# Causal latent attention with rotary embedding, then a routed-expert layer

A Trainium2 kernel in raw Bass, and a series of changes to it. Each change is traced through the code, then its result is given.

The kernel runs a prologue, an attention phase and an expert phase, each a block in which every engine has its own instruction stream and semaphores alone order the streams. In attention, steps -7 to 67 cover four pairs of batches with sixteen heads each: PE projects latents, forms transposed scores in `ST` and multiplies probabilities by values, scalar exponentiates, gpsimd adds halves and cuts the diagonal, and DVE applies the rotation and adds results into `xres`. Group latents enter through the two-slot `stk`, per-head operands through the five-slot `KQ`, and the PSUM bank `M` is shared by several products guarded by `m_free`. For each pair `xres` is loaded from `out`, receives the output projection and is stored again. The expert phase then runs 38 tiles of sorted tokens and adds their results into `out` by indirect transfers once `mixed_out` reaches 80.

## The inputs

The reference program's inputs, by name, type and shape:

~~~text
L0_attn_x: float32 [8, 512, 128]
L0_attn_c_attn_w: float32 [384, 128]
L0_attn_c_attn_b: float32 [384]
L0_attn_q2l_w: float32 [32, 8]
L0_attn_q2l_b: float32 [32]
L0_attn_kv2l_w: float32 [32, 8]
L0_attn_kv2l_b: float32 [32]
L0_attn_l2o_w: float32 [8, 32]
L0_attn_l2o_b: float32 [8]
L0_attn_wqk_w: float32 [32, 32]
L0_attn_wqk_b: float32 [32]
L0_attn_cproj_w: float32 [128, 128]
L0_attn_cproj_b: float32 [128]
L0_ffn_router_w: float32 [7, 128]
L0_ffn_routing_bias: float32 [7]
L0_ffn_sw1: float32 [352, 128]
L0_ffn_sw2: float32 [128, 352]
L0_ffn_sw3: float32 [352, 128]
L0_ffn_ew1: float32 [7, 352, 128]
L0_ffn_ew2: float32 [7, 128, 352]
L0_ffn_ew3: float32 [7, 352, 128]
~~~

## The kernel

This version passes the check below. Parts that the changes do not touch are left out, as marked.

~~~python
import numpy as np
import concourse.bass as bass
from concourse import mybir
from contextlib import ExitStack
F32 = mybir.dt.float32
F32R = mybir.dt.float32r
BF16 = mybir.dt.bfloat16
I32 = mybir.dt.int32
U32 = mybir.dt.uint32
ALU = mybir.AluOpType
ACT = mybir.ActivationFunctionType
AX = mybir.AxisListType
B, T, C = 8, 512, 128
H = 16
HD = C // H
L = 32
I = 352
E = 7
P = 128
N = B * T
NT = N // P
HG = P // L
G_PER_PAIR = H // HG
PAIRS = B // 2
PT = 2 * T
QT = T // P
STEPS = PAIRS * H
GROUPS = STEPS // HG
SLOTS = 5
SBANKS = 3
KROWS = 3 * L
SROWS = KROWS + 2
VW = HD + 1
VB = H + 2
PW = [T - P * j for j in range(QT)]
PCOLS = T + P
IC = [P, P, I - 2 * P]
TC = 512
TT = TC // P
CHUNKS = N // TC
CW = C + 2
YRING = 4
ETILES = NT + E - 1
ETABLE = ETILES + 2
MASKED = -3.0e38
SCALE = float(L) ** -0.5
FIRST, LAST = -7, STEPS + 4
KH, KL, QH, QL = range(4)
XRING = 4
ORDER = list(range(XRING, CHUNKS)) + list(range(XRING))
# ... lines 51 to 56 left out
EARLY, EARLY_W = columns(ident=P, wvr=VB * HD)
FOLD, FOLD_W = columns(oproj=G_PER_PAIR * C, kvT=G_PER_PAIR * C, cprojT=C, cproj_b=C, cbv=C, out_b=1, kvb=1,
                       router_b=E, rank=E, tri=P, ones=P, thresh=NT, tileno=ETABLE, ids=NT)
SHARED, SHARED_W = columns(wq1=2 * C, b1=2, w13s=2 * I, w2s=3 * C)
LATE, LATE_W = columns(cosr=T, sinr=T, mask=T, wqk=P, wqk_b=1, lat_b=4)
# ... lines 62 to 67 left out
def key_tile(b, slot):
    return slot if b == 0 else QT - 1 - slot
def prob_at(b, j):
    return (j if b == 0 else QT - 1 - j), (0 if 2 * PW[j] < PCOLS else PCOLS - PW[j])
def shape_constants():
# ... lines 73 to 82 left out
    return {
# ... lines 84 to 87 left out
        "cosr": np.tile(cos, (HG, 1)).astype(np.float32),
        "sinr": np.tile(sin * sign, (HG, 1)).astype(np.float32),
# ... lines 90 to 95 left out
def build(nc, d, out):
    ctx = ExitStack()
    with ctx:
        def keep(name, shape, dt):
            return ctx.enter_context(nc.sbuf_tensor(name, shape, dt))
        def sem(name):
            return ctx.enter_context(nc.semaphore(name))
        bank = [ctx.enter_context(nc.psum_tensor(f"bank{i}", [P, 512], F32)) for i in range(8)]
        latent = nc.dram_tensor("latent", [2, 2, C, N], F32, kind="Internal").ap()
        sorted_x = nc.dram_tensor("sorted_x", [ETABLE * P, CW], F32, kind="Internal").ap()
# ... lines 106 to 112 left out
        with attn_stack:
            def sb(name, shape, dt):
                return attn_stack.enter_context(nc.sbuf_tensor(name, shape, dt))
# ... lines 116 to 123 left out
def prologue(nc, d, bank, sem, early, tile_expert, const_row, wout, wl2, v_all, late, stk, dkq, latent, sorted_x, out):
    tmp = ExitStack()
    with tmp:
        def sb(name, shape, dt):
            return tmp.enter_context(nc.sbuf_tensor(name, shape, dt))
# ... lines 129 to 212 left out
        VG = 3
        HALVES = (range(NT // 2, NT), range(NT // 2))
        VGROUPS = [list(ts[k:k + VG]) for ts in HALVES for k in range(0, len(ts), VG)]
        def groups_of(s):
            return [j for j, ts in enumerate(VGROUPS) if ts[-1] // TT == ORDER[s]]
        PIECES = [(k, f, ab) for k in (1, 0) for f in range(2) for ab in range(2)]
        PROJECT = {(3, 2): 0, (4, 1): 1, (4, 2): 2, (5, 1): 3, (5, 2): 4, (6, 0): 5, (6, 1): 6, (6, 2): 7}
        XT, VBK, HB, QB, SY, FB = bank[0:2], bank[2:4], bank[0:4], bank[4:6], bank[6], bank[7]
        X3 = d["x"].rearrange("(t p) c -> p t c", p=P)
        with nc.Block() as block:
            @block.sync
            def _(sp):
                for s, i in enumerate(ORDER):
                    if s >= XRING:
                        sp.wait_ge(xn_ready, TT * (s - XRING + 1))
                        sp.wait_ge(stats_ready, s - XRING + 1)
                    sp.dma_start(x[:, i % XRING, :, :], X3[:, TT * i:TT * (i + 1), :]).then_inc(x_in[i], 16)
                    if s == XRING - 1:
                        sp.dma_start(shared[:], d["shared"]).then_inc(shared_in, 16)
                sp.dma_start(wl2_raw[:], d["wl2"]).then_inc(wl2_in, 16)
                sp.dma_start(late[:], d["late"]).then_inc(late_in, 16)
                def store_base(c):
                    sp.wait_ge(so_added, c + 1)
                    sp.dma_start(out[TC * c:TC * (c + 1), :].rearrange("(t p) c -> p t c", p=P),
                                 x[:, c % XRING, :, :]).then_inc(base_out[c % XRING], 16)
                def reload(c):
                    sp.wait_ge(base_out[c % XRING], 16)
                    sp.dma_start(x[:, c % XRING, :, :], X3[:, TT * c:TT * (c + 1), :]).then_inc(x_again[c % XRING], 16)
                for c in range(CHUNKS):
                    cols = slice(TC * c, TC * (c + 1))
                    sp.wait_ge(qk_high, 2 * c + 2)
                    sp.wait_ge(qk_low, 2 * c + 2)
                    if c == 2:
                        sp.wait_ge(latent_out, 64)
                    for hl, tile in enumerate((qkH, qkL)):
                        sp.dma_start(latent[hl, :, :, cols].rearrange("k c n -> c k n"), tile[:].bitcast(F32)
                                     ).then_inc(latent_out, 16)
                    if c == 2:
                        for G in range(2):
                            for r, hl in enumerate((0, 0, 1)):
                                sp.dma_start(stk[L * r:L * (r + 1), G, :, :].bitcast(F32),
                                             latent[hl, :, L * G:L * (G + 1), 0:PT].rearrange("k i n -> i k n")
                                             ).then_inc(stk_set, 16)
                    if c:
                        store_base(c - 1)
                    if 2 <= c < 2 + XRING:
                        reload(c - 2 + XRING)
                store_base(CHUNKS - 1)
                sp.wait_ge(latent_out, 32 * CHUNKS)
                for i in range(XRING):
                    sp.wait_ge(base_out[i], 32)
                sp.wait_ge(late_in, 16)
                sp.wait_ge(stk_set, 96)
            @block.gpsimd
            def _(pool):
                nc.gpsimd.memset(v_all[:, :, :, HD], 1.0).then_inc(v_clear, 1)
                pool.dma_start(pad[:], d["pad"]).then_inc(pad_in, 16)
                pool.wait_ge(fold_in, 16)
                nc.gpsimd.tensor_copy(xn[:, :, C + 1], ids).then_inc(ids_set, 1)
                pool.wait_ge(pad_in, 16)
                for i in range(ETABLE // 4):
                    pool.dma_start(sorted_x[4 * P * i:4 * P * (i + 1), :].rearrange("(p a) c -> p a c", p=P),
                                   pad[:]).then_inc(pad_out, 16)
                pool.wait_ge(ws_high, 1)
                nc.gpsimd.tensor_tensor(w13sL[:], w13s, w13sH[:].bitcast(F32), ALU.subtract).then_inc(ws_low, 1)
                def scatter(count):
                    for _ in range(count):
                        t = next(tiles)
                        pool.indirect_dma_start(sorted_x, bass.IndirectOffsetOnAxis(pos[:, t:t + 1], 0), xn[:, t, :],
                                                None).then_inc(row_sorted, 16)
                def add_halves(t1, t2, f, used, added):
                    half = slice(T * f, T * (f + 1))
                    pool.wait_ge(fb_used, used)
                    nc.gpsimd.tensor_tensor(t1[:, half], t1[:, half], t2[:, half], ALU.add).then_inc(added, 1)
                def low_half(kind, full, high, f, ready, low):
                    half = slice(T * f, T * (f + 1))
                    pool.wait_ge(ready, f + 1)
                    nc.gpsimd.tensor_tensor(dkq[:, kind, 0, half], full[:, half], dkq[:, high, 0, half].bitcast(F32),
                                            ALU.subtract).then_inc(low, 1)
                tiles = iter(range(NT))
                pool.wait_ge(pos_ready, 1)
                pool.wait_ge(weights_set, 1)
                pool.wait_ge(ids_set, 1)
                pool.wait_ge(pad_out, 16 * (ETABLE // 4))
                scatter(14)
                add_halves(tk1, tk2, 0, 2, k0_added)
                scatter(2)
                add_halves(tk1, tk2, 1, 4, k0_added)
                scatter(3)
                add_halves(tq1, tq2, 0, 6, q0_added)
                low_half(KL, tk1, KH, 0, k0_high, k0_low)
                scatter(3)
                add_halves(tq1, tq2, 1, 8, q0_added)
                low_half(KL, tk1, KH, 1, k0_high, k0_low)
                scatter(5)
                low_half(QL, tq2, QH, 0, q0_full, q0_low)
                scatter(5)
                low_half(QL, tq2, QH, 1, q0_full, q0_low)
                pool.wait_ge(row_sorted, 16 * NT)
                pool.wait_ge(k0_low, 2)
                pool.wait_ge(q0_low, 2)
            @block.scalar
            def _(act):
# ... lines 316 to 369 left out
                def key_high(f):
                    half = slice(T * f, T * (f + 1))
                    act.wait_ge(k0_added, f + 1)
                    nc.scalar.copy(dkq[:, KH, 0, half], tk1[:, half]).then_inc(k0_high, 1)
                def query_high(f):
                    half = slice(T * f, T * (f + 1))
# ... lines 376 to 400 left out
            def _(pe):
# ... lines 402 to 440 left out
                FOLDS = {0: fold_bias, 2: fold_out, 3: fold_const}
# ... lines 442 to 450 left out
                def split_product(out_, wH, wL, aH, aL):
                    nc.tensor.matmul(out_, wH, aH, start=True, stop=False)
                    nc.tensor.matmul(out_, wH, aL, start=False, stop=False)
                    return nc.tensor.matmul(out_, wL, aH, start=False, stop=True)
# ... lines 455 to 528 left out
            def _(dve):
# ... lines 530 to 557 left out
                def fold_out():
                    dve.wait_ge(wout_ready, 1)
                    nc.vector.tensor_copy(wout[:], FB[:, 2 * C:3 * C]).then_inc(wout_copied, 1)
                def fold_const():
                    dve.wait_ge(const_ready, 1)
                    nc.vector.tensor_tensor(const_row[:], FB[:, 3 * C:4 * C], cproj_b, ALU.add
                                            ).then_inc(const_copied, 1)
                FOLDS = {1: fold_heads, 3: fold_bias, 5: fold_out, 6: fold_const}
# ... lines 566 to 730 left out
def attention(nc, d, bank, sem, sb, early, late, wout, wl2, v_all, stk, dkq, w13, w13_in, mixed_out, latent, out):
    KQ = sb("KQ", [P, 2, SLOTS, PT], F32R)
# ... lines 733 to 748 left out
    S = bank[0:SBANKS]
    ST = bank[SBANKS:SBANKS + 2]
    Y, PA, M = bank[5], bank[6], bank[7]
    MXT = M[0:2 * QT, 0:P]
    y_clear, ones_set = sem("y_clear"), sem("ones_set")
    stk_in = [sem(f"stk_in{i}") for i in range(2)]
    pa_ready, pa_used = sem("pa_ready"), sem("pa_used")
    k_added, q_added, kh_ready, kl_ready = sem("k_added"), sem("q_added"), sem("kh_ready"), sem("kl_ready")
    wq_ready, qh_ready, qf_ready, ql_ready = sem("wq_ready"), sem("qh_ready"), sem("qf_ready"), sem("ql_ready")
# ... lines 758 to 762 left out
    y_copied, z_ready, rz_ready, z_used = sem("y_copied"), sem("z_ready"), sem("rz_ready"), sem("z_used")
    ynT_ready, ynT_copied, out_ready, o_added = sem("ynT_ready"), sem("ynT_copied"), sem("out_ready"), sem("o_added")
    xres_in = sem("xres_in")
    def chunk(n):
        k = n - FIRST
        return 1 + k // HG, k % HG
    def live(G):
        return 1 <= G < GROUPS
    def latent_product(n):
        if n % 2 == 0 and (n + 8) % HG == 0 and live((n + 8) // HG):
            return (n + 8) // HG, 0
        if n % 2 == 0 and (n + 6) % HG == 0 and live((n + 6) // HG):
            return (n + 6) // HG, 1
        return None, None
    def turn_part(n):
        pair, part = (n - 20) // H, (n - 20) % H
        return (pair, part // 2) if 0 <= pair < PAIRS - 1 and part in (0, 2) else (None, None)
    def out_part(n):
        return turn_part(n - 1)
    def row_sums(n):
        pair = (n - 5) // 2
        return pair if n % 2 == 1 and 0 <= pair < STEPS // 2 else None
    def values_of(n):
        pair = n // 2 - 1
        return pair if 0 <= pair < STEPS // 2 else None
    with nc.Block() as block:
        @block.sync
        def _(sp):
            def load_latents(G, r):
                pair, g = G // G_PER_PAIR, G % G_PER_PAIR
                if G >= 3 and r == 0:
                    sp.wait_ge(pa_ready, 8 * (G - 2))
                sp.dma_start(stk[L * r:L * (r + 1), G % 2, :, :].bitcast(F32),
                             latent[(0, 0, 1)[r], :, L * g:L * (g + 1), PT * pair:PT * (pair + 1)
                                    ].rearrange("k i n -> i k n")).then_inc(stk_in[G % 2], 16)
            for n in range(FIRST, LAST):
                G, part = chunk(n)
                m = n + 1
                if 0 <= m < STEPS:
                    sp.wait_ge(mxT_copied, m + 1)
                    for hl in range(2):
                        sp.dma_start(KQ[KROWS + hl:KROWS + hl + 1, 1, m % SLOTS, :].bitcast(F32),
                                     mxT[:, m % 2, hl, :].bitcast(F32)).then_inc(mx_in[m % 2], 16)
                m = n + 4
                if 0 <= m < STEPS:
                    g, h, slot = m // HG, m % HG, m % SLOTS
                    if h == 0 and g:
                        sp.wait_ge(kl_ready, 2 * g)
                        sp.wait_ge(qh_ready, 2 * g)
                        sp.wait_ge(ql_ready, 2 * g)
                    if m >= SLOTS:
                        sp.wait_ge(st_ready, 8 * (m - SLOTS) + 8)
                    rows = slice(L * h, L * (h + 1))
                    for r, parts in enumerate((slice(KH, QH + 1, 2), slice(KH, QL + 1, 3), slice(KL, QH + 1))):
                        sp.dma_start(KQ[L * r:L * (r + 1), :, slot, :].bitcast(F32),
                                     dkq[rows, parts, g % 2, :].bitcast(F32)).then_inc(filled[slot], 16)
                if part < 3 and live(G + 1):
                    load_latents(G + 1, part)
                if n % H == 8 and 0 <= n - H < STEPS:
                    pair = n // H - 1
                    sp.wait_ge(o_added, 2 * pair + 2)
                    sp.dma_start(out[PT * pair:PT * (pair + 1), :].rearrange("(t p) c -> p t c", p=P),
                                 xres[:]).then_inc(mixed_out, 16)
                if n % H == 9 and 0 <= n < STEPS:
                    pair = n // H
                    if pair:
                        sp.wait_ge(mixed_out, 16 * pair)
                    sp.dma_start(xres[:], out[PT * pair:PT * (pair + 1), :].rearrange("(t p) c -> p t c", p=P)
                                 ).then_inc(xres_in, 16)
            for m in range(STEPS - HG, STEPS):
                sp.wait_ge(filled[m % SLOTS], 48 * (m // SLOTS + 1))
            sp.dma_start(w13, d["w13"]).then_inc(w13_in, 16)
            for half in range(2):
                sp.wait_ge(o_added, 2 * (PAIRS - 1) + half + 1)
                rows = slice(PT * (PAIRS - 1) + T * half, PT * (PAIRS - 1) + T * (half + 1))
                sp.dma_start(out[rows, :].rearrange("(t p) c -> p t c", p=P),
                             xres[:, QT * half:QT * (half + 1), :]).then_inc(mixed_out, 16)
        @block.gpsimd
        def _(pool):
            nc.gpsimd.memset(KQ[KROWS:P, 0, :, :].bitcast(F32), -1.0).then_inc(ones_set, 1)
            pool.wait_ge(ones_set, 1)
            def add_k(G, f):
                half = slice(T * f, T * (f + 1))
                pool.wait_ge(pa_used, 8 * (G - 1) + 2 * f + 2)
                nc.gpsimd.tensor_tensor(tk1[:, half], tk1[:, half], tk2[:, half], ALU.add).then_inc(k_added, 1)
            def add_q(G, f):
                half = slice(T * f, T * (f + 1))
                pool.wait_ge(pa_used, 8 * (G - 1) + 4 + 2 * f + 2)
                nc.gpsimd.tensor_tensor(tq1[:, half], tq1[:, half], tq2[:, half], ALU.add).then_inc(q_added, 1)
            def low_k(G, f):
                half = slice(T * f, T * (f + 1))
                pool.wait_ge(kh_ready, 2 * (G - 1) + f + 1)
                nc.gpsimd.tensor_tensor(dkq[:, KL, G % 2, half], tk1[:, half], dkq[:, KH, G % 2, half].bitcast(F32),
                                        ALU.subtract).then_inc(kl_ready, 1)
            def low_q(G, f):
                half = slice(T * f, T * (f + 1))
                pool.wait_ge(qf_ready, 2 * (G - 1) + f + 1)
                nc.gpsimd.tensor_tensor(dkq[:, QL, G % 2, half], tq2[:, half], dkq[:, QH, G % 2, half].bitcast(F32),
                                        ALU.subtract).then_inc(ql_ready, 1)
            WORK = {(0, -1): (add_q, 1, 1), (0, 1): (low_k, 1, 1), (1, 1): (add_k, 0, 0), (1, 2): (low_q, 1, 0),
                    (2, -1): (low_q, 1, 1), (2, 0): (add_k, 0, 1), (3, -1): (add_q, 0, 0), (3, 2): (low_k, 0, 0)}
            def work(n, slot):
                G, part = chunk(n)
                if (part, slot) in WORK:
                    op, back, f = WORK[part, slot]
                    if live(G - back):
                        op(G - back, f)
            for n in range(FIRST, LAST):
                work(n, -1)
                for slot in range(QT):
                    if 0 <= n < STEPS:
                        pool.wait_ge(exp_done, 8 * n + 2 * slot + 2)
                        step = min(PW[slot], PCOLS - PW[slot])
                        diag = prob[:, n % 4, slot, 0:2 * step].rearrange("p (b k) -> p b k", b=2)[:, :, 0:P]
                        nc.gpsimd.affine_select(out=diag, in_=diag, compare_op=ALU.is_ge, fill=0.0, base=0,
                                                pattern=[[0, 2], [1, P]], channel_multiplier=-1
                                                ).then_inc(cut_done, 1)
                    work(n, slot)
        @block.scalar
        def _(act):
            def high_k(G, f):
                half = slice(T * f, T * (f + 1))
                act.wait_ge(k_added, 2 * (G - 1) + f + 1)
                if G >= 2 and f == 0:
                    for m in range(HG * (G - 2), HG * (G - 1)):
                        act.wait_ge(filled[m % SLOTS], 48 * (m // SLOTS + 1))
                nc.scalar.copy(dkq[:, KH, G % 2, half], tk1[:, half]).then_inc(kh_ready, 1)
            for n in range(FIRST, LAST):
                G, part = chunk(n)
                wG, wf = latent_product(n)
                for i in range(8):
                    if 0 <= n < STEPS:
                        if i == 0 and n >= 4:
                            act.wait_ge(pv_done, n // 2 - 1)
                        b = i % 2
                        j = key_tile(b, i // 2)
                        cell, at = prob_at(b, j)
                        act.wait_ge(st_ready, 8 * n + i + 1)
                        lo, q0 = P * j, min(P * j, T - 2 * P)
                        nc.scalar.activation(prob[:, n % 4, cell, at:at + PW[j]], ST[i % 2][:, lo - q0:T - q0],
                                             ACT.Exp, scale=SCALE).then_inc(exp_done, 1)
                    m = n + 1
                    if i == 0 and 0 <= m < STEPS:
                        act.wait_ge(mxT_ready, m + 1)
                        if m >= 2:
                            act.wait_ge(mx_in[m % 2], 32 * (m // 2))
                        nc.scalar.copy(mxT[:, m % 2, 0, :], MXT).then_inc(mxT_high, 1)
                    pair = values_of(n)
                    if i == 7 and n % 2 == 1 and pair is not None:
                        act.wait_ge(pv_done, pair + 1)
                        if pair:
                            act.wait_ge(z_ready, pair)
                        nc.scalar.copy(ysb[:], Y[:]).then_inc(y_copied, 1)
                    pair, f = turn_part(n)
                    if i == 3 and pair is not None:
                        act.wait_ge(ynT_ready, 2 * pair + f + 1)
                        if 2 * pair + f:
                            act.wait_ge(out_ready, 2 * pair + f)
                        nc.scalar.copy(yT[:], M[:]).then_inc(ynT_copied, 1)
                    if part == 3 and i in (1, 5) and live(G):
                        high_k(G, i // 4)
                    if wG is not None and i == 5:
                        half = slice(T * wf, T * (wf + 1))
                        act.wait_ge(wq_ready, 2 * (wG - 1) + wf + 1)
                        nc.scalar.activation(dkq[:, QH, wG % 2, half], M[:], ACT.Identity, bias=wqk_b
                                             ).then_inc(qh_ready, 1)
                    if wG is not None and i == 6:
                        half = slice(T * wf, T * (wf + 1))
                        nc.scalar.activation(tq2[:, half], M[:], ACT.Identity, bias=wqk_b).then_inc(qf_ready, 1)
            for half in range(2):
                act.wait_ge(ynT_ready, 2 * (PAIRS - 1) + half + 1)
                if half == 0:
                    act.wait_ge(out_ready, 2 * (PAIRS - 1))
                    act.wait_ge(kl_ready, 2 * GROUPS - 2)
                nc.scalar.copy((yT, tk1)[half][:, 0:T], (PA, ST[0])[half][:]).then_inc(ynT_copied, 1)
        @block.tensor
        def _(pe):
            issued = {"mx": 0, "z": 0, "yt": 0, "o": 0, "wq": 0}
            def m_free():
                for key, s in (("mx", mxT_copied), ("z", z_used), ("yt", ynT_copied), ("o", o_added),
                               ("wq", qf_ready)):
                    if issued[key]:
                        pe.wait_ge(s, issued[key])
            def value_round(pair, j, first, final):
# ... lines 947 to 962 left out
                if final:
                    last.then_inc(pv_done, 1)
            def project(G, part, ab):
                f = part % 2
                kd = 2 - 2 * (part // 2) + ab
                use = 8 * (G - 1) + 2 * part + ab
                if part == 0 and ab == 0 and G >= 2:
                    pe.wait_ge(stk_in[G % 2], 48 * (G // 2))
                if use:
                    pe.wait_ge(pa_used, use)
                nc.tensor.matmul(PA[:], wl2[:, kd, :], stk[:, G % 2, 1 - part // 2, T * f:T * (f + 1)], start=True,
                                 stop=True).then_inc(pa_ready, 1)
            for n in range(FIRST, LAST):
                G, part = chunk(n)
                for slot in range(QT):
# ... lines 978 to 991 left out
                    if 0 <= n < STEPS:
                        for b in range(2):
# ... lines 994 to 996 left out
                            if n == 0 and slot == 0 and b == 0:
                                pe.wait_ge(ones_set, 1)
                            if slot == 0 and b == 0:
                                pe.wait_ge(mx_in[n % 2], 32 * (n // 2 + 1))
                            if k >= 2:
                                pe.wait_ge(exp_done, k - 1)
                            nc.tensor.matmul(ST[b][:, 0:T - q0],
                                             KQ[0:SROWS, 0, n % SLOTS, T * b + P * j:T * b + P * (j + 1)],
                                             KQ[0:SROWS, 1, n % SLOTS, T * b + q0:T * (b + 1)],
                                             start=True, stop=True).then_inc(st_ready, 1)
                    m = n + 1
                    if slot == 0 and 0 <= m < STEPS:
                        pe.wait_ge(s_max, 8 * m + 8)
                        m_free()
                        nc.tensor.transpose(MXT, mx[:, m % 2, :], ident).then_inc(mxT_ready, 1)
                        issued["mx"] += 1
                    if slot in (1, 3) and live(G):
                        project(G, part, (1, 3).index(slot))
                    pair, f = turn_part(n)
                    if slot == 1 and pair is not None:
# ... lines 1017 to 1029 left out
                    if slot == 1 and pair is not None:
                        pe.wait_ge(y_copied, pair + 1)
                        m_free()
                        Z = M[:].rearrange("p (b q c) -> p q b c", b=2, q=QT)
                        for q in range(QT):
                            last = nc.tensor.transpose(Z[:, q], ysb[:, P * q:P * (q + 1)], ident)
                        last.then_inc(z_ready, 1)
                        issued["z"] += 1
                    pair, f = out_part(n)
                    if slot == 3 and pair is not None:
                        m_free()
                        for t in range(QT):
                            last = nc.tensor.matmul(M[:, C * t:C * (t + 1)], yT[:, P * t:P * (t + 1)], wout[:],
                                                    start=True, stop=True, skip_group_check=True)
                        last.then_inc(out_ready, 1)
                        issued["o"] += 1
                    pair = values_of(n)
                    if (n % 2, slot) == (0, 1) and pair is not None:
                        value_round(pair, 2, True, False)
                    if (n % 2, slot) == (0, 3) and pair is not None:
                        value_round(pair, 3, False, False)
                    if (n % 2, slot) == (1, 0) and pair is not None:
                        value_round(pair, 1, False, False)
                    if (n % 2, slot) == (1, 2) and pair is not None:
                        value_round(pair, 0, False, True)
            pe.wait_ge(z_used, STEPS // 2)
            pe.wait_ge(pa_used, 8 * GROUPS - 8)
            pe.wait_ge(exp_done, 8 * STEPS)
            pe.wait_ge(s_max, 8 * STEPS)
            for half in range(2):
                for t in range(QT):
                    last = nc.tensor.transpose((PA, ST[0])[half][:, P * t:P * (t + 1)],
                                               yn[:, (PAIRS - 1) % 2, QT * half + t, :], ident)
                last.then_inc(ynT_ready, 1)
            for half in range(2):
                pe.wait_ge(ynT_copied, 2 * (PAIRS - 1) + half + 1)
                for t in range(QT):
                    last = nc.tensor.matmul(S[half][:, C * t:C * (t + 1)], (yT, tk1)[half][:, P * t:P * (t + 1)],
                                            wout[:], start=True, stop=True, skip_group_check=True)
                last.then_inc(out_ready, 1)
        @block.vector
        def _(dve):
            nc.vector.memset(Y[:], 0.0).then_inc(y_clear, 1)
            def rope(G, part, ab):
                f = part % 2
                half = slice(T * f, T * (f + 1))
                t1, t2 = ((tk1, tk2), (tq1, tq2))[part // 2]
                kd = 2 - 2 * (part // 2) + ab
                if G > 1 and part // 2 == 0 and ab == 0:
                    dve.wait_ge(kl_ready, 2 * (G - 2) + f + 1)
                if G > 1 and part // 2 == 1 and ab == 0:
                    dve.wait_ge(wq_ready, 2 * (G - 2) + f + 1)
                    dve.wait_ge(ql_ready, 2 * (G - 2) + f + 1)
                dve.wait_ge(pa_ready, 8 * (G - 1) + 2 * part + ab + 1)
                nc.vector.scalar_tensor_tensor((t1, t2)[ab][:, half], PA[:], lat_b[:, kd:kd + 1], (cosr, sinr)[ab],
                                               ALU.add, ALU.mult).then_inc(pa_used, 1)
            for n in range(FIRST, LAST):
                G, part = chunk(n)
                for i in range(8):
                    if 0 <= n + 2 < STEPS:
                        m = n + 2
                        b = i % 2
# ... lines 1092 to 1103 left out
                    m = n + 1
                    if i == 1 and 0 <= m < STEPS:
                        dve.wait_ge(mxT_high, m + 1)
                        nc.vector.tensor_tensor(mxT[:, m % 2, 1, :], MXT, mxT[:, m % 2, 0, :].bitcast(F32),
                                                ALU.subtract).then_inc(mxT_copied, 1)
                    pair, f = out_part(n)
                    if i == 7 and pair is not None:
                        dve.wait_ge(out_ready, 2 * pair + f + 1)
                        dve.wait_ge(xres_in, 16 * (pair + 1))
                        rows = xres[:, QT * f:QT * (f + 1), :].rearrange("p t c -> p (t c)")
                        nc.vector.tensor_tensor(rows, rows, M[:], ALU.add).then_inc(o_added, 1)
                    if i in (5, 7) and live(G):
                        rope(G, part, i // 7)
                    pair = row_sums(n)
                    if i == 5 and pair is not None:
                        Z = M[:].rearrange("p (t h c) -> p t h c", t=2 * QT, h=2)
# ... lines 1120 to 1126 left out
                        nc.vector.tensor_tensor(o, Z[:, :, :, 0:HD], rz[:].unsqueeze(3).to_broadcast([P, 2 * QT, 2, HD]),
                                                ALU.mult).then_inc(z_used, 1)
            dve.wait_ge(xres_in, 16 * PAIRS)
            for half in range(2):
                dve.wait_ge(out_ready, 2 * (PAIRS - 1) + half + 1)
                rows = xres[:, QT * half:QT * (half + 1), :].rearrange("p t c -> p (t c)")
                nc.vector.tensor_tensor(rows, rows, S[half][:], ALU.add).then_inc(o_added, 1)
def experts(nc, d, bank, sem, early, w13, w13_in, mixed_out, tile_expert, const_row, sorted_x, out):
    tmp = ExitStack()
    with tmp:
        def sb(name, shape, dt):
            return tmp.enter_context(nc.sbuf_tensor(name, shape, dt))
# ... lines 1139 to 1150 left out
        XL = 5
        XW = ETABLE // XL
# ... lines 1153 to 1160 left out
        XT, Y, GT = bank[4], bank[5], bank[6:8]
        ON_POOL = [e for e in range(E) if e % 3 == 2]
        ON_DVE = [e for e in range(E) if e % 3 != 2]
        xs_rows = sorted_x.rearrange("(t p) c -> p t c", p=P)
        with nc.Block() as block:
            @block.sync
            def _(sp):
                for i in range(XL):
                    sp.dma_start(xs[:, XW * i:XW * (i + 1), :], xs_rows[:, XW * i:XW * (i + 1), :]
                                 ).then_inc(xs_in[i], 16)
                    if i == 0:
                        sp.dma_start(w2[:], d["w2"]).then_inc(w2_in, 16)
            @block.gpsimd
            def _(pool):
                for e in ON_POOL:
                    pool.wait_ge(w_high, e + 1)
                    nc.gpsimd.tensor_tensor(w13L[:, e, :], w13[:, e, :], w13H[:, e, :].bitcast(F32), ALU.subtract
                                            ).then_inc(w_low[1], 1)
                pool.wait_ge(mixed_out, 16 * (PAIRS + 1))
                for t in range(ETILES):
                    pool.wait_ge(tokens_ready, t // XW + 1)
                    pool.wait_ge(y_copied, t + 1)
                    if t >= 2:
                        pool.wait_ge(scattered[t % 2], 16 * (t // 2))
                    pool.indirect_dma_start(out, bass.IndirectOffsetOnAxis(token[:, t:t + 1], 0), ye[:, t % YRING, :],
                                            None, compute_op=ALU.add).then_inc(scattered[t % 2], 16)
                for i in range(2):
                    pool.wait_ge(scattered[i], 16 * (ETILES // 2))
            @block.scalar
            def _(act):
                def copy_xT(t):
                    act.wait_ge(xsT_ready, t + 1)
                    if t >= 2:
                        act.wait_ge(h_ready, t - 1)
                    nc.scalar.copy(xsH[:, t % 2, :], XT[:, P * (t % 2):P * (t % 2 + 1)]).then_inc(xs_high, 1)
                act.wait_ge(w13_in, 16)
                for e in range(E):
                    nc.scalar.copy(w13H[:, e, :], w13[:, e, :]).then_inc(w_high, 1)
                for t in range(2):
                    copy_xT(t)
                for t in range(ETILES):
                    act.wait_ge(h_ready, t + 1)
                    if t >= 2:
                        act.wait_ge(gate_done, t - 1)
                    nc.scalar.activation(g1[:, t % 2, :], bank[2 * (t % 2)][:, 0:I], ACT.Silu).then_inc(silu_done, 1)
                    if t + 2 < ETILES:
                        copy_xT(t + 2)
            @block.tensor
            def _(pe):
                def split_product(out_, wH, wL, aH, aL):
                    nc.tensor.matmul(out_, wH, aH, start=True, stop=False)
                    nc.tensor.matmul(out_, wH, aL, start=False, stop=False)
                    return nc.tensor.matmul(out_, wL, aH, start=False, stop=True)
                def x_transpose(t):
                    if t % XW == 0:
                        pe.wait_ge(xs_in[t // XW], 16)
                    if t >= 1:
                        pe.wait_ge(xs_low, t)
                    nc.tensor.transpose(XT[:, P * (t % 2):P * (t % 2 + 1)], xs[:, t, 0:C], ident
                                        ).then_inc(xsT_ready, 1)
                x_transpose(0)
                x_transpose(1)
                pe.wait_ge(w_low[0], len(ON_DVE))
                pe.wait_ge(w_low[1], len(ON_POOL))
                e_of = {}
                for t in range(ETILES + 2):
                    if t < ETILES:
                        e = pe.value_load(tile_expert[0:1, t:t + 1], min_val=0, max_val=E - 1)
                        e_of[t] = e
                        pe.wait_ge(xs_low, t + 1)
                        if t >= 2:
                            pe.wait_ge(gate_done, t - 1)
                        for half in range(2):
                            cols = slice(I * half, I * (half + 1))
                            last = split_product(bank[2 * (t % 2) + half][:, 0:I], xsH[:, t % 2, :], xsL[:, t % 2, :],
                                                 w13H[:, bass.ds(e, 1), cols], w13L[:, bass.ds(e, 1), cols])
                        last.then_inc(h_ready, 1)
                    if t + 2 < ETILES:
                        x_transpose(t + 2)
                    if 1 <= t <= ETILES:
                        u = t - 1
                        pe.wait_ge(gate_done, u + 1)
                        if u >= 2:
                            pe.wait_ge(gT_copied, u - 1)
                        for k in range(3):
                            last = nc.tensor.transpose(GT[u % 2][0:IC[k], P * k:P * (k + 1)],
                                                       gg[:, u % 2, P * k:P * k + IC[k]], ident)
                        last.then_inc(gT_ready, 1)
                    if t >= 2:
                        u = t - 2
                        if u == 0:
                            pe.wait_ge(w2_in, 16)
                        pe.wait_ge(gT_copied, u + 1)
                        if u >= 1:
                            pe.wait_ge(y_copied, u)
                        for k in range(3):
                            last = nc.tensor.matmul(Y[:, P * (u % 2):P * (u % 2 + 1)], gT[0:IC[k], u % 2, k, :],
                                                    w2[0:IC[k], bass.ds(e_of[u], 1), k, :], start=(k == 0),
                                                    stop=(k == 2), skip_group_check=True)
                        last.then_inc(y_ready, 1)
            @block.vector
            def _(dve):
                def low_xT(t):
                    dve.wait_ge(xs_high, t + 1)
                    if t >= 2:
                        dve.wait_ge(h_ready, t - 1)
                    nc.vector.tensor_tensor(xsL[:, t % 2, :], XT[:, P * (t % 2):P * (t % 2 + 1)],
                                            xsH[:, t % 2, :].bitcast(F32), ALU.subtract).then_inc(xs_low, 1)
                for e in ON_DVE:
                    dve.wait_ge(w_high, e + 1)
                    nc.vector.tensor_tensor(w13L[:, e, :], w13[:, e, :], w13H[:, e, :].bitcast(F32), ALU.subtract
                                            ).then_inc(w_low[0], 1)
                low_xT(0)
                low_xT(1)
                for t in range(ETILES + 2):
                    if t < ETILES:
                        dve.wait_ge(silu_done, t + 1)
                        if t >= 2:
                            dve.wait_ge(gT_ready, t - 1)
                        nc.vector.tensor_tensor(gg[:, t % 2, :], g1[:, t % 2, :], bank[2 * (t % 2) + 1][:, 0:I],
                                                ALU.mult).then_inc(gate_done, 1)
                    if t % XW == 0:
                        last = min(t + XW, ETILES)
                        dve.wait_ge(xs_in[t // XW], 16)
                        nc.vector.tensor_copy(token[:, t:last], xs[:, t:last, C + 1]).then_inc(tokens_ready, 1)
                    if t + 2 < ETILES:
                        low_xT(t + 2)
                    if t >= 2:
                        u = t - 2
                        dve.wait_ge(y_ready, u + 1)
                        if u >= YRING:
                            dve.wait_ge(scattered[u % 2], 16 * ((u - YRING) // 2 + 1))
                        nc.vector.scalar_tensor_tensor(ye[:, u % YRING, :], Y[:, P * (u % 2):P * (u % 2 + 1)],
                                                       xs[:, u, C:C + 1], const_row[:], ALU.mult, ALU.add
                                                       ).then_inc(y_copied, 1)
                    if 1 <= t <= ETILES:
                        u = t - 1
                        dve.wait_ge(gT_ready, u + 1)
                        if u >= 2:
                            dve.wait_ge(y_ready, u - 1)
                        nc.vector.tensor_copy(gT[:, u % 2, 0:2, :].rearrange("p k t -> p (k t)"),
                                              GT[u % 2][:, 0:2 * P])
                        nc.vector.tensor_copy(gT[0:IC[2], u % 2, 2, :], GT[u % 2][0:IC[2], 2 * P:3 * P]
                                              ).then_inc(gT_copied, 1)
# ... lines 1305 to 1310 left out
def kernel(L0_attn_x, L0_attn_c_attn_w, L0_attn_c_attn_b, L0_attn_q2l_w, L0_attn_q2l_b, L0_attn_kv2l_w,
# ... lines 1312 to 1334 left out
    arrays = {
        "x": a(L0_attn_x).reshape(N, C),
        "early": packed(EARLY, EARLY_W, ident=k["ident"], wvr=wvr),
        "fold": packed(FOLD, FOLD_W, oproj=oproj, kvT=kvT, cprojT=a(L0_attn_cproj_w).T,
                       cproj_b=np.broadcast_to(a(L0_attn_cproj_b), (P, C)),
                       cbv=np.broadcast_to(cb[2 * C:, None], (C, P)), out_b=np.tile(a(L0_attn_l2o_b), H),
                       kvb=np.tile(kv2lb, HG), router_b=np.broadcast_to(a(L0_ffn_routing_bias), (P, E)),
# ... lines 1342 to 1345 left out
        "late": packed(LATE, LATE_W, cosr=k["cosr"], sinr=k["sinr"], mask=k["mask"],
                       wqk=block_diagonal(wqk.T, HG), wqk_b=np.tile(a(L0_attn_wqk_b), HG),
                       lat_b=np.stack([np.tile(z, HG) for z in (q2lb, q2lb[swap], kv2lb, kv2lb[swap])], axis=1)),
        "wl2": np.tile(kinds, (3, 1, 1)),
# ... lines 1350 to 1355 left out
    d = {k[3:]: nc.dram_tensor(k, z.shape, mybir.dt.from_np(z.dtype), kind="ExternalInput").ap()
         for k, z in arrays.items()}
    out = nc.dram_tensor("out_0", (N + 2 * P, C), F32, kind="ExternalOutput").ap()
# ... lines 1359 to 1362 left out
~~~

## The check

Each version is built for the chip and then run in the instruction-level simulator with its race detector on. The run must end, and the outputs must be finite and agree with the reference within bounds. A version can fail by a data race (a PSUM bank conflict among them), a semaphore race, a deadlock, NaN or inf, wrong values, a read of memory that it has not written, or a refusal by the build. The simulator fills memory that was never written with NaN and refuses most reads of bytes that still belong to an earlier tile.

## Change 1, to the kernel above

~~~diff
--- before.py
+++ after.py
@@ -788,15 +788,7 @@
     with nc.Block() as block:
         @block.sync
         def _(sp):
-            def load_latents(G, r):
-                pair, g = G // G_PER_PAIR, G % G_PER_PAIR
-                if G >= 3 and r == 0:
-                    sp.wait_ge(pa_ready, 8 * (G - 2))
-                sp.dma_start(stk[L * r:L * (r + 1), G % 2, :, :].bitcast(F32),
-                             latent[(0, 0, 1)[r], :, L * g:L * (g + 1), PT * pair:PT * (pair + 1)
-                                    ].rearrange("k i n -> i k n")).then_inc(stk_in[G % 2], 16)
             for n in range(FIRST, LAST):
-                G, part = chunk(n)
                 m = n + 1
                 if 0 <= m < STEPS:
                     sp.wait_ge(mxT_copied, m + 1)
@@ -816,26 +808,13 @@
                     for r, parts in enumerate((slice(KH, QH + 1, 2), slice(KH, QL + 1, 3), slice(KL, QH + 1))):
                         sp.dma_start(KQ[L * r:L * (r + 1), :, slot, :].bitcast(F32),
                                      dkq[rows, parts, g % 2, :].bitcast(F32)).then_inc(filled[slot], 16)
-                if part < 3 and live(G + 1):
-                    load_latents(G + 1, part)
-                if n % H == 8 and 0 <= n - H < STEPS:
-                    pair = n // H - 1
-                    sp.wait_ge(o_added, 2 * pair + 2)
-                    sp.dma_start(out[PT * pair:PT * (pair + 1), :].rearrange("(t p) c -> p t c", p=P),
-                                 xres[:]).then_inc(mixed_out, 16)
-                if n % H == 9 and 0 <= n < STEPS:
-                    pair = n // H
-                    if pair:
-                        sp.wait_ge(mixed_out, 16 * pair)
-                    sp.dma_start(xres[:], out[PT * pair:PT * (pair + 1), :].rearrange("(t p) c -> p t c", p=P)
-                                 ).then_inc(xres_in, 16)
             for m in range(STEPS - HG, STEPS):
                 sp.wait_ge(filled[m % SLOTS], 48 * (m // SLOTS + 1))
             sp.dma_start(w13, d["w13"]).then_inc(w13_in, 16)
             for half in range(2):
                 sp.wait_ge(o_added, 2 * (PAIRS - 1) + half + 1)
                 rows = slice(PT * (PAIRS - 1) + T * half, PT * (PAIRS - 1) + T * (half + 1))
-                sp.dma_start(out[rows, :].rearrange("(t p) c -> p t c", p=P),
+                sp.dma_start(out[rows, :].rearrange("(p t) c -> p t c", t=QT),
                              xres[:, QT * half:QT * (half + 1), :]).then_inc(mixed_out, 16)
         @block.gpsimd
         def _(pool):
@@ -887,8 +866,28 @@
                     for m in range(HG * (G - 2), HG * (G - 1)):
                         act.wait_ge(filled[m % SLOTS], 48 * (m // SLOTS + 1))
                 nc.scalar.copy(dkq[:, KH, G % 2, half], tk1[:, half]).then_inc(kh_ready, 1)
+            def load_latents(G, r):
+                pair, g = G // G_PER_PAIR, G % G_PER_PAIR
+                if G >= 3 and r == 0:
+                    act.wait_ge(pa_ready, 8 * (G - 2))
+                act.dma_start(stk[L * r:L * (r + 1), G % 2, :, :].bitcast(F32),
+                             latent[(0, 0, 1)[r], :, L * g:L * (g + 1), PT * pair:PT * (pair + 1)
+                                    ].rearrange("k i n -> i k n")).then_inc(stk_in[G % 2], 16)
             for n in range(FIRST, LAST):
                 G, part = chunk(n)
+                if part < 3 and live(G + 1):
+                    load_latents(G + 1, part)
+                if n % H == 8 and 0 <= n - H < STEPS:
+                    pair = n // H - 1
+                    act.wait_ge(o_added, 2 * pair + 2)
+                    act.dma_start(out[PT * pair:PT * (pair + 1), :].rearrange("(f p t) c -> p f (t c)", f=2, t=QT),
+                                 xres[:].rearrange("p (f t) c -> p f (t c)", f=2)).then_inc(mixed_out, 16)
+                if n % H == 9 and 0 <= n < STEPS:
+                    pair = n // H
+                    if pair:
+                        act.wait_ge(mixed_out, 16 * pair)
+                    act.dma_start(xres[:].rearrange("p (f t) c -> p f (t c)", f=2), out[PT * pair:PT * (pair + 1), :].rearrange("(f p t) c -> p f (t c)", f=2, t=QT)
+                                 ).then_inc(xres_in, 16)
                 wG, wf = latent_product(n)
                 for i in range(8):
                     if 0 <= n < STEPS:
@@ -1039,7 +1038,7 @@
                     if slot == 3 and pair is not None:
                         m_free()
                         for t in range(QT):
-                            last = nc.tensor.matmul(M[:, C * t:C * (t + 1)], yT[:, P * t:P * (t + 1)], wout[:],
+                            last = nc.tensor.matmul(M[:, C * t:C * (t + 1)], yT[:, t:T:QT], wout[:],
                                                     start=True, stop=True, skip_group_check=True)
                         last.then_inc(out_ready, 1)
                         issued["o"] += 1
@@ -1064,7 +1063,7 @@
             for half in range(2):
                 pe.wait_ge(ynT_copied, 2 * (PAIRS - 1) + half + 1)
                 for t in range(QT):
-                    last = nc.tensor.matmul(S[half][:, C * t:C * (t + 1)], (yT, tk1)[half][:, P * t:P * (t + 1)],
+                    last = nc.tensor.matmul(S[half][:, C * t:C * (t + 1)], (yT, tk1)[half][:, t:T:QT],
                                             wout[:], start=True, stop=True, skip_group_check=True)
                 last.then_inc(out_ready, 1)
         @block.vector
@@ -1222,11 +1221,12 @@
                 x_transpose(1)
                 pe.wait_ge(w_low[0], len(ON_DVE))
                 pe.wait_ge(w_low[1], len(ON_POOL))
-                e_of = {}
+                def expert_of(t):
+                    return pe.value_load(tile_expert[0:1, t:t + 1], min_val=0, max_val=E - 1)
+                e_of = {0: expert_of(0)}
                 for t in range(ETILES + 2):
                     if t < ETILES:
-                        e = pe.value_load(tile_expert[0:1, t:t + 1], min_val=0, max_val=E - 1)
-                        e_of[t] = e
+                        e = e_of[t]
                         pe.wait_ge(xs_low, t + 1)
                         if t >= 2:
                             pe.wait_ge(gate_done, t - 1)
@@ -1235,6 +1235,8 @@
                             last = split_product(bank[2 * (t % 2) + half][:, 0:I], xsH[:, t % 2, :], xsL[:, t % 2, :],
                                                  w13H[:, bass.ds(e, 1), cols], w13L[:, bass.ds(e, 1), cols])
                         last.then_inc(h_ready, 1)
+                    if t + 1 < ETILES:
+                        e_of[t + 1] = expert_of(t + 1)
                     if t + 2 < ETILES:
                         x_transpose(t + 2)
                     if 1 <= t <= ETILES:
~~~

The change issues the `stk` loads and all `xres` transfers but the final stores from the scalar queue, remaps `xres` rows to match `t:T:QT` slices, and calls `value_load` one tile earlier. Two things are to be checked: whether scalar's waits on `pa_ready`, `o_added` and `mixed_out` need no later scalar instruction, and whether `xres` loads, stores and output matmuls agree on each row's token.

At part 0 of group G, in step n = 4G - 11, scalar's load for group G + 1 waits for `pa_ready` at 8(G - 1), the eight projections of group G - 1. PE issues them in steps n - 4 to n - 1. The last needs `pa_used` from `rope` in DVE step n - 1, whose `ql_ready` rests on `qf_ready` from scalar step n - 3. The `o_added` wait at step 24 + 16·pair needs DVE's adds of steps 21 and 23 + 16·pair, fed by `yT` copies of scalar steps 20 and 22 + 16·pair. `mixed_out` at step 25 + 16·pair rests on the store one step before. Every wait looks back.

The load puts row 512f + 4p + t at `xres[p, 4f + t]`. Slice `t:T:QT` takes 128 columns, so partition p of block t is token 4p + t, and both stores, `(f p t)` and the final `(p t)`, write that row. `mixed_out` ends at 3·16 + 2·16 = 80. Each `e_of[t + 1]` reads the same cell and is set before its use.

Verdict: it passes the check.

Result: the version passed the check.

## Change 2, on top of change 1

~~~diff
--- before.py
+++ after.py
@@ -918,8 +918,8 @@
                         if 2 * pair + f:
                             act.wait_ge(out_ready, 2 * pair + f)
                         nc.scalar.copy(yT[:], M[:]).then_inc(ynT_copied, 1)
-                    if part == 3 and i in (1, 5) and live(G):
-                        high_k(G, i // 4)
+                    if part == 3 and i in (3, 6) and live(G):
+                        high_k(G, (3, 6).index(i))
                     if wG is not None and i == 5:
                         half = slice(T * wf, T * (wf + 1))
                         act.wait_ge(wq_ready, 2 * (wG - 1) + wf + 1)
~~~

The change issues the two `high_k` copies of a group at `i` equal to 3 and 6 instead of 1 and 5. Two things are to be checked: whether every wait on `kh_ready`, including `low_k` on gpsimd, is met without a cycle through `exp_done`, and whether the second `high_k`, still ahead of the `tq2` activation, gets `k_added` without needing that activation's `qf_ready`.

Group G reaches part 3 at step n = 4G - 8; group 1 does so at n = -4, before any exponential runs, and later groups at n of 0 or more. Gpsimd's `low_k(G, 0)` sits at slot 2 of that step, behind `exp_done` 8n + 6, and waits for `kh_ready` 2(G - 1) + 1. Scalar now issues that copy at `i` = 3, before the exponentials at `i` = 4 and 5 which complete that `exp_done` count. Its own wait, `k_added` 2(G - 1) + 1, comes from `add_k(G, 0)` at gpsimd step n - 2. `low_k(G, 1)` runs at step n + 1, slot 1, already behind exponentials that follow scalar's `i` = 6. No circle forms. `rope` still overwrites each half of `tk1` only after that half's `kl_ready`, hence after that half's copy.

The second copy waits for `k_added` 2(G - 1) + 2, from `add_k(G, 1)` at gpsimd step n - 1, slot 0. Ahead of it on that queue, `low_q(G - 1, 1)` needs only `qf_ready` 2(G - 2) + 2, given at scalar step n - 2. The `tq2` activation of step n gives 2(G - 1) + 1, a higher count. The copy touches `tk1` and `dkq`, not `M`.

Verdict: it passes the check.

Result: the version passed the check.

## Change 3, on top of change 2

~~~diff
--- before.py
+++ after.py
@@ -1038,7 +1038,7 @@
                     if slot == 3 and pair is not None:
                         m_free()
                         for t in range(QT):
-                            last = nc.tensor.matmul(M[:, C * t:C * (t + 1)], yT[:, t:T:QT], wout[:],
+                            last = nc.tensor.matmul(M[:, C * t:C * (t + 1)], yT[:, P * t:P * (t + 1)], wout[:],
                                                     start=True, stop=True, skip_group_check=True)
                         last.then_inc(out_ready, 1)
                         issued["o"] += 1
~~~

The change makes the output matmuls inside the step loop read `yT` in contiguous blocks of `P` columns instead of columns `t:T:QT`. Two things are to be checked: whether each partition and block of `M` holds the same token as the `xres` element to which it is added, and whether the loop's pairs and the last pair's `S[half]` matmuls each agree with the row pattern of their store.

In the version it starts from, scalar loads `xres` with `"(f p t) c -> p f (t c)"`, so `xres[p, 4f + t]` holds row 512f + 4p + t. DVE adds `M` to `xres[:, QT * f:QT * (f + 1), :]` position by position, partition p and block t to partition p and block t. With `yT[:, P * t:P * (t + 1)]` as the stationary operand, partition p of block t in `M` is column 128t + p of `yT`, the projection of token 128t + p. The sum therefore joins residual row 4p + t with the projection of another token, except where 127t = 3p, that is rows 0 and 511 of a half. Partition 1 of block 0 adds token 1's projection to row 4.

The loop's store uses the load's pattern, so each residual returns to its own row, all but those with the wrong projection attached. `turn_part` admits pairs 0, 1 and 2, so batches 0 to 5 are affected. The last pair's `S[half]` matmuls keep `t:T:QT` and their store keeps `(p t)`, so that pair agrees. Six of eight batches come out wrong.

Verdict: it gives wrong values.

Result: the version gave wrong values.

~~~text
output 0 (8, 512, 128): relative error 7.084e-02 (under 2e-2 is asked for); farthest at (2, 12, 94): -0.2539217472076416 for -0.9605885744094849
~~~

## Change 4, on top of change 2

~~~diff
--- before.py
+++ after.py
@@ -814,7 +814,7 @@
             for half in range(2):
                 sp.wait_ge(o_added, 2 * (PAIRS - 1) + half + 1)
                 rows = slice(PT * (PAIRS - 1) + T * half, PT * (PAIRS - 1) + T * (half + 1))
-                sp.dma_start(out[rows, :].rearrange("(p t) c -> p t c", t=QT),
+                sp.dma_start(out[rows, :].rearrange("(t p) c -> p t c", p=P),
                              xres[:, QT * half:QT * (half + 1), :]).then_inc(mixed_out, 16)
         @block.gpsimd
         def _(pool):
~~~

The change makes the final two stores from `xres` to `out` use the row pattern `(t p)` instead of `(p t)`. Two things are to be checked: whether the token order left in `S[half]` by the `t:T:QT` matmuls is the order in which the final store writes rows, and whether the last pair's `xres` load places each residual row where that store returns it to the same row.

In the version it starts from, the tail matmuls use `(yT, tk1)[half][:, t:T:QT]`, the columns t, t + 4, up to t + 508. Partition p of block t in `S[half]` is therefore the projection of token 4p + t. The changed store reads `out[rows, :]` as `"(t p) c -> p t c", p=P`, which sends partition p and block t to row 128t + p. The two agree only where 127t = 3p, at rows 0 and 511 of each half. Partition 1 of block 0 carries token 4 and is written to row 1.

The last pair's load, issued by scalar at step 57, uses `"(f p t) c -> p f (t c)"`, so the residual at that position is row 4p + t as well. DVE's add is right, and the sum is then written to the wrong row, residual included. Pairs 0 to 2 store through scalar with the load's own pattern and are untouched. Both stores still fill 512 rows, and `mixed_out` still reaches 80, so the experts add onto permuted rows in batches 6 and 7.

Verdict: it gives wrong values.

Result: the version gave wrong values.

~~~text
output 0 (8, 512, 128): relative error 6.568e-01 (under 2e-2 is asked for); farthest at (6, 244, 9): -4.244521141052246 for 2.1056318283081055
~~~
